# A change to a kernel

A Trainium2 kernel in raw Bass. Each change is traced through the code before it is run; then its result is given, and at the end why.

## The inputs

From the reference program:

~~~python
kernel_name = 'mk_hybrid_d1_jaxref_r4_30c344'
~~~

The reference program's inputs, by name, type and shape:

~~~text
L0_attn_a_x: float32 [16, 1024, 256]
L0_attn_a_log_Lam_real: float32 [64]
L0_attn_a_Lam_imag: float32 [64]
L0_attn_a_B_real: float32 [64, 256]
L0_attn_a_B_imag: float32 [64, 256]
L0_attn_a_C_real: float32 [256, 64]
L0_attn_a_C_imag: float32 [256, 64]
L0_attn_a_D: float32 [256]
L0_attn_a_log_dt: float32 [1]
L0_attn_a_W_out: float32 [256, 256]
L0_attn_a_b_out: float32 [256]
L0_attn_b_Wqkv: float32 [256, 768]
L0_attn_b_bqkv: float32 [768]
L0_attn_b_Wproj: float32 [256, 256]
L0_attn_b_bproj: float32 [256]
L0_ffn_cn_w1: float32 [256, 256]
L0_ffn_cn_b1: float32 [256]
L0_ffn_cn_w2: float32 [256, 128]
L0_ffn_cn_b2: float32 [128]
L0_ffn_cn_w3: float32 [128, 64]
L0_ffn_cn_b3: float32 [64]
L0_ffn_cn_w4: float32 [64, 1]
L0_ffn_cn_b4: float32 [1]
L0_ffn_gc_w1: float32 [256, 128]
L0_ffn_gc_b1: float32 [128]
L0_ffn_gc_w2: float32 [128, 64]
L0_ffn_gc_b2: float32 [64]
L0_ffn_gc_w3: float32 [64, 1]
L0_ffn_gc_b3: float32 [1]
L0_ffn_adaptive_range: float32 [1]
~~~

## The kernel

This version passes the check below. Parts that the changes do not touch are left out, as marked.

~~~python
from contextlib import ExitStack
import numpy as np
import concourse.bass as bass
from concourse import mybir
F32 = mybir.dt.float32
BF16 = mybir.dt.bfloat16
F32R = mybir.dt.float32r
I32 = mybir.dt.int32
ALU = mybir.AluOpType
ACT = mybir.ActivationFunctionType
AX = mybir.AxisListType
P = 128
D = 256
KT = D // P
L = 1024
CH = 512
TT = CH // P
NCH = L // CH
# ... lines 19 to 21 left out
class Chain:
    def __init__(self, eng, sem):
        self.eng, self.sem, self.n = eng, sem, 0
    def __call__(self, instruction):
        self.n += 1
        instruction.then_inc(self.sem, 1)
        self.eng.wait_ge(self.sem, self.n)
def make_identities(nc, sem, identf, identb):
    identity_zero, identity_one = sem("identity_zero"), sem("identity_one")
# ... lines 31 to 40 left out
def ssm_phase(nc, sem, identf, x, x1, log_lam, lam_imag, b_real, b_imag, c_real, c_imag, d_skip, log_dt,
              w_out, b_out, next_loads):
    N = log_lam.shape[0]
    n_chunks = x.shape[0] * NCH
# ... lines 45 to 48 left out
    with ExitStack() as ctx:
        def sb(name, shape, dt=F32):
            return ctx.enter_context(nc.sbuf_tensor("ssm_" + name, shape, dt))
        cos_t, sin_t = sb("cos", [P, L]), sb("sin", [P, L])
# ... lines 53 to 55 left out
        out_cos_w = sb("out_cos_w", [P, D])
        out_sin_w = sb("out_sin_w", [P, D])
# ... lines 58 to 64 left out
        xnT, xnT_lo = [[sb(f"{n}{k}", [P, KT, CH], F32R) for k in range(2)] for n in ("xnT", "xnT_lo")]
        y = [sb(f"y{k}", [P, TT, D]) for k in range(2)]
        stats = [sb(f"stats{k}", [P, TT, 6]) for k in range(2)]
        moments = [sb(f"moments{k}", [P, TT, 2]) for k in range(2)]
        rstd = [sb(f"rstd{k}", [P, TT]) for k in range(2)]
        var_eps = [sb(f"var_eps{k}", [P, TT]) for k in range(2)]
        carrier = sb("carrier", [1, 1])
        minus_half, eps = sb("minus_half", [P, TT]), sb("eps", [P, TT])
        u_cos, u_sin, u = sb("u_cos", [P, CH]), sb("u_sin", [P, CH]), sb("u", [P, CH])
# ... lines 74 to 86 stand in the diff
            pool.wait_ge(eps_added, n + 1)
            if old:
                pool.wait_ge(xn_ready, n - 1)
            nc.gpsimd.tensor_tensor(rstd[k][:, :], var_eps[k][:, :], minus_half[:, :], ALU.pow).then_inc(rstd_ready, 1)
        def normalise(dve, n, it, k, old):
            dve.wait_ge(x_loaded[k], 16 * it + 16)
# ... lines 93 to 102 left out
        def scale(dve, n, k, old):
# ... lines 104 to 106 left out
            for t in range(TT):
                last = nc.vector.tensor_scalar(xn[k][:, t, :], xt[k][:, t, :], moments[k][:, t, 0:1],
                                               rstd[k][:, t:t + 1], ALU.subtract, ALU.mult)
            last.then_inc(xn_ready, 1)
        def low(dve, n, k):
            for f in range(KT):
                dve.wait_ge(xnT_ready, KT * n + f + 1)
                nc.vector.tensor_tensor(xnT_lo[k][:, f, :], turned_ps[:, f, :], xnT[k][:, f, :],
                                        ALU.subtract).then_inc(xnT_lo_ready, 1)
        def evacuate(act, n, k, old):
            act.wait_ge(turned, KT * n + 1)
            if old:
                act.wait_ge(out_ready, n - 1)
            for f in range(KT):
                if f:
                    act.wait_ge(turned, KT * n + f + 1)
                nc.scalar.activation(xnT[k][:, f, :], turned_ps[:, f, :], ACT.Copy).then_inc(xnT_ready, 1)
# ... lines 124 to 132 left out
        with ExitStack() as pre:
            def sbp(name, shape, dt=F32):
                return pre.enter_context(nc.sbuf_tensor("ssm_pre_" + name, shape, dt))
# ... lines 136 to 150 left out
            names = ("columns_loaded", "loaded", "pool_step", "column_step", "dt_ready", "decay_ready", "bst_scaled", "w_turned",
                     "weights_step", "w_evacuated", "out_w_ready", "angle_ready", "cos_angle_ready",
                     "table_done", "steps_ready")
            (columns_loaded, loaded, pool_step, column_step, dt_ready, decay_ready, bst_scaled, w_turned, weights_step,
             w_evacuated, out_w_ready, angle_ready, cos_angle_ready, table_done, steps_ready) = [
                 sem("ssm_pre_" + n) for n in names]
# ... lines 157 to 172 left out
            with nc.Block() as block:
# ... lines 174 to 183 left out
                def _(pool):
                    step = Chain(pool, pool_step)
                    nc.gpsimd.memset(eps[:, :], EPS).then_inc(const_ready, 1)
                    nc.gpsimd.memset(minus_half[:, :], -0.5).then_inc(const_ready, 1)
# ... lines 188 to 195 left out
                    step(nc.gpsimd.tensor_scalar(col[:, 6:7], col[:, 5:6], -1.0, 0.0, ALU.mult, ALU.add))
                    nc.gpsimd.tensor_tensor(decay[:, :], euler[:, :], col[:, 6:7], ALU.pow).then_inc(decay_ready, 1)
                    pool.wait_ge(decay_ready, 1)
                    pool.wait_ge(const_ready, 2)
                    rstds(pool, 0, 0, False)
                @block.vector
                def _(dve):
# ... lines 203 to 212 left out
                    for i in range(3):
                        step(v.tensor_copy(bits[:, i:i + 1], rest))
                        step(v.tensor_copy(col[:, 8 + i:9 + i], bits[:, i:i + 1]))
                        step(v.tensor_tensor(col[:, 12 + i:13 + i], rest, col[:, 8 + i:9 + i], ALU.subtract))
# ... lines 217 to 220 left out
                    for i, (part, c) in enumerate(products):
                        step(v.tensor_scalar(col[:, 18:19], col[:, 8 + part:9 + part], c, None, ALU.mult))
                        step(v.tensor_scalar(col[:, 19:20], col[:, 18:19], ROUND, ROUND, ALU.add, ALU.subtract))
                        step(v.tensor_tensor(col[:, 20:21], col[:, 18:19], col[:, 19:20], ALU.subtract))
                        step(v.tensor_tensor(col[:, 21 + i:22 + i], col[:, total:total + 1], col[:, 20:21], ALU.add))
                        total = 21 + i
                    whole = col[:, total:total + 1]
                    step(v.tensor_scalar(col[:, 28:29], whole, ROUND, ROUND, ALU.add, ALU.subtract))
                    step(v.tensor_tensor(col[:, 29:30], whole, col[:, 28:29], ALU.subtract))
                    step(v.tensor_scalar(col[:, 30:31], col[:, 29:30], ROUND / 4096, ROUND / 4096, ALU.add, ALU.subtract))
                    step(v.tensor_tensor(col[:, 31:32], col[:, 29:30], col[:, 30:31], ALU.subtract))
# ... lines 232 to 238 left out
                    def fraction(dst, src):
                        step(v.tensor_scalar(tmp[:, :], src, ROUND, ROUND, ALU.add, ALU.subtract))
                        step(v.tensor_tensor(dst, src, tmp[:, :], ALU.subtract))
# ... lines 242 to 244 left out
                    step(v.scalar_tensor_tensor(out=ang[:, :], in0=steps[:, :], scalar=col[:, 31:32], in1=ang[:, :],
                                                op0=ALU.mult, op1=ALU.add))
                    step(v.tensor_scalar(tmp[:, :], ang[:, :], ROUND, ROUND, ALU.add, ALU.subtract))
                    v.tensor_tensor(ang[:, :], ang[:, :], tmp[:, :], ALU.subtract).then_inc(angle_ready, 1)
                    dve.wait_ge(w_turned, 1)
# ... lines 250 to 260 left out
                    step(v.tensor_scalar(steps[:, :], ang[:, :], 0.25, None, ALU.add))
                    step(v.tensor_scalar(tmp[:, :], steps[:, :], ROUND, ROUND, ALU.add, ALU.subtract))
                    v.tensor_tensor(steps[:, :], steps[:, :], tmp[:, :], ALU.subtract).then_inc(cos_angle_ready, 1)
                    low(dve, 0, 0)
                    dve.wait_ge(out_w_ready, 1)
                    weights = ((bu_parts, bu_w), (bu_turned_parts, bu_turned_w), (skip_parts, skip_w))
                    for parts, w in weights:
                        last = v.tensor_copy(parts[0][:, :, :], w[:, :, :])
                    step(last)
                    for parts, w in weights:
# ... lines 271 to 276 stand in the diff
                    act.wait_ge(angle_ready, 1)
                    nc.scalar.activation(sin_t[:, :], ang[:, :], ACT.Sin, scale=TWO_PI).then_inc(table_done, 1)
                    act.wait_ge(cos_angle_ready, 1)
                    nc.scalar.activation(cos_t[:, :], steps[:, :], ACT.Sin, scale=TWO_PI).then_inc(table_done, 1)
                    act.wait_ge(table_done, 2)
                @block.tensor
                def _(pe):
# ... lines 284 to 291 left out
                    last.then_inc(w_turned, 1)
# ... lines 293 to 295 left out
                    for m, lhs in enumerate((cl_cos, cl_sin)):
# ... lines 297 to 299 left out
        bu_ps = [ctx.enter_context(nc.psum_tensor(f"ssm_bu{k}", [P, 2, CH], F32)) for k in range(2)]
        out_ps = ctx.enter_context(nc.psum_tensor("ssm_out", [P, TT, D], F32))
        n_steps = n_chunks // 2
        with nc.Block() as block:
            @block.sync
            def _(sp):
                def load(n, k, old):
                    if old:
                        sp.wait_ge(xn_ready, n - 1)
                        sp.wait_ge(xb_ready, n - 1)
                    sp.dma_start(xt[k][:, :, :], xs[n]).then_inc(x_loaded[k], 16)
                def store(n, k):
                    sp.wait_ge(y_ready, n + 1)
# ... lines 313 to 320 left out
                for k in range(2):
                    sp.wait_ge(y_stored[k], 16 * 2)
                for dst, chunk, loaded in next_loads(x1s):
                    sp.dma_start(dst, chunk).then_inc(loaded, 16)
                for n in range(2 * (n_steps - 1) - 1, n_chunks):
                    store(n, n % 2)
                for k in range(2):
# ... lines 328 to 335 stand in the diff
                    if old:
                        pool.wait_ge(y_ready, n - 1)
                    nc.gpsimd.tensor_tensor(xb[k][:, :, :], xt[k][:, :, :],
                                            bias_row[:, :].unsqueeze(1).to_broadcast([P, TT, D]),
                                            ALU.add).then_inc(xb_ready, 1)
                residual_bias(0, 0, 0, False)
                chunk(1, 0, 1, False)
# ... lines 343 to 357 stand in the diff
                                                 ALU.mult, ALU.add).then_inc(w_ready, 1)
# ... lines 359 to 365 stand in the diff
                    dve.wait_ge(xb_ready, n + 1)
                    if old:
                        dve.wait_ge(y_stored[k], 16 * it)
                    nc.vector.tensor_tensor(y[k][:, :, :], out_ps[:, :, :], xb[k][:, :, :],
# ... lines 370 to 383 stand in the diff
                with dve.Fori(1, n_steps - 1) as it:
                    for k in range(2):
                        slot(2 * it + k, it, k, True, True)
                it = n_steps - 1
                slot(2 * it, it, 0, True, False)
# ... lines 389 to 398 stand in the diff
                    for f in range(KT):
                        pe.wait_ge(xnT_ready, KT * n + f + 1)
                        if old and f == 0:
                            pe.wait_ge(u_parts, n - 1)
                        for m, parts in enumerate((bu_parts, bu_turned_parts)):
                            for i in range(2):
                                pe.matmul(bu_ps[k][:, m, :], parts[i][:, f, :], xnT[k][:, f, :],
                                          start=(f == 0 and i == 0), stop=False)
                    for f in range(KT):
                        pe.wait_ge(xnT_lo_ready, KT * n + f + 1)
                        for m, parts in enumerate((bu_parts, bu_turned_parts)):
                            last = pe.matmul(bu_ps[k][:, m, :], parts[0][:, f, :], xnT_lo[k][:, f, :],
                                             start=False, stop=(f == KT - 1))
                    last.then_inc(bu_ready, 1)
# ... lines 413 to 424 stand in the diff
                project(0, 0, False)
                def slot(n, k, first, old):
                    turn(pe, n + 1, 1 - k, False)
                    project(n + 1, 1 - k, old or k == 1)
                    out(n, k, first)
                slot(0, 0, True, False)
# ... lines 431 to 436 left out
def ffn_semaphores(sem):
    names = ("stats_done moments_done eps_added rstd_ready std_ready z0_ready "
# ... lines 439 to 441 left out
             "prod_ready a_two_ready prods_ready b_pos_ready a_std_ready base_ready y_ready").split()
    return ([sem(f"ffn_x_loaded{c}") for c in range(2 * NCH)], [sem(f"ffn_y_stored{c}") for c in range(2 * NCH)],
            [sem("ffn_" + n) for n in names])
def ffn_phase(nc, sem, shared, start, name, identf, x1, x2, cn, gc, adaptive_range, early=None):
    HALF, QUARTER = D // 2, D // 4
    CHAINS = 2 * NCH
# ... lines 448 to 455 left out
    with ExitStack() as ctx:
        def sb(n, shape, dt=F32):
            return ctx.enter_context(nc.sbuf_tensor(name + n, shape, dt))
        def psum(n, shape):
            return ctx.enter_context(nc.psum_tensor(name + n, shape, F32))
        def sems(names):
            return [sem(name + n) for n in names.split()]
# ... lines 463 to 482 left out
        zT_hi, zT_lo = sb("zT_hi", [P, KT, CH], F32R), sb("zT_lo", [P, KT, CH], F32R)
        zT_hi_other, zT_lo_other = sb("zT_hi_other", [P, KT, CH], F32R), sb("zT_lo_other", [P, KT, CH], F32R)
        h1 = [sb(f"h1_{k}", [P, KT, CH]) for k in range(2)]
        h2 = [sb(f"h2_{k}", [P, CH]) for k in range(2)]
        h3 = sb("h3", [P, CH])
# ... lines 488 to 503 left out
        zT_ps = psum("zTp", [P, CH])
        uv_ps = [psum(f"uvp{k}", [P, 2 * D]) for k in range(2)]
        turned_ps = psum("turned", [P, KT, CH])
# ... lines 507 to 509 left out
        (stats_done, moments_done, eps_added, rstd_ready, std_ready, z0_ready,
# ... lines 511 to 513 left out
         prod_ready, a_two_ready, prods_ready, b_pos_ready, a_std_ready, base_ready, y_ready) = counted
        w1_loaded, loaded, const_ready, weights_rounded, weights_ready, columns_ready = sems(
            "w1_loaded loaded const_ready weights_rounded weights_ready columns_ready")
# ... lines 517 to 542 left out
        with nc.Block() as block:
            @block.sync
            def _(sp):
# ... lines 546 to 548 left out
                def store(it, c):
                    sp.wait_ge(y_ready, CHAINS * it + c + 1)
                    sp.dma_start(ys[CHAINS * (it - start) + c], y[c][:, :, :]).then_inc(y_stored[c], 16)
                with nc.allow_non_contiguous_dma(reason="a few short columns, once"):
# ... lines 553 to 558 left out
                    sp.wait_ge(const_ready, 6)
# ... lines 560 to 563 left out
                def step(it, s, first, second_last, last):
                    more = not second_last
                    if not first:
                        store(it - 1, 0)
                        store(it - 1, 1)
                    if more:
                        load(it + 2, 0)
                        load(it + 2, 1)
                    if not first:
                        store(it - 1, 2)
                        store(it - 1, 3)
                    if more:
                        load(it + 2, 2)
                        load(it + 2, 3)
# ... lines 578 to 583 left out
            def _(pool):
                g = nc.gpsimd
                g.memset(eps[:, :], EPS).then_inc(const_ready, 1)
                g.memset(minus_half[:, :], -0.5).then_inc(const_ready, 1)
                g.memset(ones2[:, :, :], 1.0).then_inc(const_ready, 1)
                g.memset(minus_ones2[:, :, :], -1.0).then_inc(const_ready, 1)
                g.memset(w4[:, :], 0.0).then_inc(const_ready, 1)
                g.memset(base_ones[:, :], 1.0).then_inc(const_ready, 1)
                pool.wait_ge(const_ready, 6)
                def rstds(it, s, c):
                    n = CHAINS * it + c
                    pool.wait_ge(moments_done, n + 1)
                    g.tensor_tensor(var_eps[:, :], of_batch(moments, it, c)[:, :, 1], eps[:, :], ALU.add).then_inc(eps_added, 1)
# ... lines 597 to 601 left out
                def after_two(it, j):
                    pool.wait_ge(coupling_ready, PAIRS * it + 2 + j + 1)
                    one, two = c_pos[0][j], c_pos[1][j]
                    g.tensor_tensor(b_two[j][:, :, :], one[:, :, :], two[:, :, :], ALU.add)
                    g.tensor_tensor(prod[:, :, :], one[:, :, :], two[:, :, :], ALU.mult).then_inc(prod_ready, 1)
                    pool.wait_ge(prod_ready, 2 * it + j + 1)
                    g.tensor_tensor(a_two[j][:, :, :], ones2[:, :, :], prod[:, :, :], ALU.subtract).then_inc(a_two_ready, 1)
                    pool.wait_ge(a_two_ready, 2 * it + j + 1)
                def base(it, s, j):
# ... lines 611 to 616 left out
                    g.tensor_tensor(a_three[:, :, :], a_two[j][:, :, :], prod_a[:, :, :], ALU.subtract)
                    g.tensor_tensor(b_pos[j][:, :, :], b_two[j][:, :, :], prod_b[:, :, :], ALU.add).then_inc(b_pos_ready, 1)
                    pool.wait_ge(b_pos_ready, n + 1)
                    for k in range(2):
                        g.tensor_tensor(a_std[j][:, :, k], a_three[:, :, k], of_batch(std, it, 2 * j + k)[:, :], ALU.add)
                    g.tensor_tensor(b_neg[j][:, :, :], b_pos[j][:, :, :], minus_ones2[:, :, :], ALU.mult).then_inc(a_std_ready, 1)
                    pool.wait_ge(a_std_ready, n + 1)
                    for k in range(2):
# ... lines 625 to 628 left out
                        for t in range(TT):
                            last = g.tensor_scalar(y[c][:, t, :], of_batch(z0, it, c)[:, t, :], a_std[j][:, t, k:k + 1],
                                                   of_batch(moments, it, c)[:, t, 0:1], ALU.mult, ALU.add)
                        last.then_inc(base_ready, 1)
                def step(it, s, first, second_last, last):
                    if first:
                        rstds(it + 1, 1 - s, 0)
                    if not last:
                        rstds(it + 1, 1 - s, 1)
                    if not first:
                        base(it - 1, 1 - s, 1)
                    if not last:
                        rstds(it + 1, 1 - s, 2)
                        rstds(it + 1, 1 - s, 3)
                    after_two(it, 0)
                    after_two(it, 1)
                    if not second_last:
                        rstds(it + 2, s, 0)
                    base(it, s, 0)
# ... lines 648 to 652 left out
            def _(dve):
# ... lines 654 to 672 left out
                def normalise(it, s, c):
                    before = it - len(z0[c])
                    if before >= start:
                        dve.wait_ge(y_ready, CHAINS * before + c + 1)
                    dve.wait_ge(rstd_ready, CHAINS * it + c + 1)
                    for t in range(TT):
                        last = v.tensor_scalar(of_batch(z0, it, c)[:, t, :], xt[c][:, t, :], of_batch(moments, it, c)[:, t, 0:1],
                                               rstd[c][:, t:t + 1], ALU.subtract, ALU.mult)
                    last.then_inc(z0_ready, 1)
                def low(it, c, f):
                    dve.wait_ge(zT_hi_ready, KT * (CHAINS * it + c) + f + 1)
                    v.tensor_tensor(zT_lo[:, f, :], zT_ps[:, :], zT_hi[:, f, :], ALU.subtract).then_inc(zT_lo_ready, 1)
                def low_at_start(c, f):
# ... lines 686 to 689 left out
                    v.tensor_tensor(lo[:, f, :], banks_at_start[c % 2][f], hi[:, f, :], ALU.subtract).then_inc(zT_lo_ready, 1)
                def couple(it, p):
                    g, i, j = PAIRS * it + p, p // 2, p % 2
                    if i == 0:
                        dve.wait_ge(global_ready, 3 * (it + 1))
                        v.tensor_scalar(kappa[:, j, 0:1], tanh_global[:, j:j + 1], ar_cols[:, 2:3], 0.1, ALU.mult,
                                        ALU.add).then_inc(kappa_pos, 1)
# ... lines 697 to 701 left out
                    if i == 0:
                        v.tensor_scalar(c_neg[j][:, :, :], tanh_token[:, :, :], ar_cols[:, 1:2], kappa[:, j, 1:2],
                                        ALU.mult, ALU.add)
                    v.tensor_scalar(c_pos[i][j][:, :, :], tanh_token[:, :, :], ar_cols[:, 0:1], kappa[:, j, 0:1],
                                    ALU.mult, ALU.add).then_inc(coupling_ready, 1)
                    dve.wait_ge(coupling_ready, g + 1)
                def rotate(s, m):
                    i, c, k, j = m // CHAINS, m % CHAINS, m % 2, m // 2 % 2
                    old, new = (uv0(s, c), uv1[c]) if i == 0 else (uv1[c], uv1[c])
                    for t in range(TT):
                        last = v.scalar_tensor_tensor(out=new[:, t, 0:D], in0=old[:, t, D:2 * D],
                                                      scalar=c_pos[i][j][:, t, k:k + 1], in1=old[:, t, 0:D],
                                                      op0=ALU.mult, op1=ALU.add)
                    last.then_inc(rotated, 1)
                def rotate_other(s, c):
                    k, j = c % 2, c // 2
                    old = uv0(s, c)
                    for t in range(TT):
                        last = v.scalar_tensor_tensor(out=uv1[c][:, t, D:2 * D], in0=old[:, t, 0:D],
                                                      scalar=c_neg[j][:, t, k:k + 1], in1=old[:, t, D:2 * D],
                                                      op0=ALU.mult, op1=ALU.add)
                    last.then_inc(rotated, 1)
                def finish(it, s, c):
# ... lines 725 to 734 left out
                    last.then_inc(y_ready, 1)
# ... lines 736 to 746 left out
                def step(it, s, first, second_last, last):
                    for m in range(SLOTS):
                        c = prepared_in(m)
                        if c is not None and not last and m != 2:
                            low(it + 1, c, m % 2)
                        if m == 0 and first:
                            measure(it + 1, 1 - s, 0)
                            normalise(it + 1, 1 - s, 0)
                        if m == 0 and not last:
                            measure(it + 1, 1 - s, 1)
                        if m == 0 and not first:
                            finish(it - 1, 1 - s, 0)
                        if m == 0 and not last:
                            low(it + 1, 0, 0)
                        if m == 0 and not first:
                            finish(it - 1, 1 - s, 1)
                        if m == 1 and not first:
                            behind(it - 1, 1 - s, PAIRS - 1)
                        if m == 1 and not last:
                            normalise(it + 1, 1 - s, 1)
                        if m in (4, 6) and not last:
                            measure(it + 1, 1 - s, m // 2)
                        if m in (4, 6) and not first:
                            finish(it - 1, 1 - s, m // 2)
                        if m in (5, 7) and not last:
                            normalise(it + 1, 1 - s, m // 2)
                        if m % 2 and m >= 3:
                            behind(it, s, (m - 3) // 2)
                        if m == 10 and not second_last:
                            measure(it + 2, s, 0)
                        if m == 11 and not second_last:
                            normalise(it + 2, s, 0)
# ... lines 779 to 812 left out
            def _(act):
                a = nc.scalar.activation
                def high(it, c, f, old):
# ... lines 816 to 818 left out
                    a(zT_hi[:, f, :], zT_ps[:, :], ACT.Copy, accum_out=sums[:, c, f:f + 1]).then_inc(zT_hi_ready, 1)
                def keep(it, s, c, t):
# ... lines 821 to 824 left out
                    a(uv0(s, c)[:, t, :], uv_ps[t % 2][:, :], ACT.Copy).then_inc(uv_free, 1)
# ... lines 826 to 860 left out
                def step(it, s, first, second_last, last):
                    for m in range(SLOTS):
                        old = not first or m >= 2
                        c = prepared_in(m) if not last else None
                        pair = (m - 3) // 2 if m % 2 and m >= 3 else None
                        if m % 2:
                            if pair is not None:
                                gelu3(it, pair, not first or pair > 0)
                            elif not first:
                                gelu3(it - 1, PAIRS - 1, True)
                            if m == 1:
                                context(it, 2)
                            if c is not None:
                                high(it + 1, c, 1, True)
                            gelu1(it, m, old)
                            gelu2(it, m - 1, not first or m >= 3)
                            if pair is not None:
                                tanh(it, pair, not first or pair > 0)
                            elif not first:
                                tanh(it - 1, PAIRS - 1, True)
                            if c is not None:
                                for t in range(TT):
                                    keep(it + 1, 1 - s, c, t)
                        else:
                            if c is not None:
                                high(it + 1, c, 0, True)
                            if m:
                                gelu2(it, m - 1, not first or m >= 3)
                            elif not first:
                                gelu2(it - 1, SLOTS - 1, True)
                            if m == 0:
                                context(it, 0)
                            gelu1(it, m, old)
                            if m == 0:
                                context(it, 1)
# ... lines 896 to 915 left out
            def _(pe):
# ... lines 917 to 928 left out
                def products(it, c, tiles, first, parts):
                    pe.wait_ge(zT_lo_ready, KT * (CHAINS * it + c + 1))
                    for t in tiles:
                        n, cols = TT * (CHAINS * it + c) + t, slice(t * P, (t + 1) * P)
                        if not first or t >= 2:
                            pe.wait_ge(uv_free, n - 1)
                        terms = [(parts[0], wuv_hi), (parts[0], wuv_lo), (parts[1], wuv_hi)]
# ... lines 936 to 994 left out
                def step(it, s, first, second_last, last):
                    for m in range(SLOTS):
                        c = prepared_in(m) if not last else None
                        pair = (m - 3) // 2 if m % 2 and m >= 3 else None
                        if m % 2:
                            if pair is not None:
                                layer3(it, pair, first and pair == 0)
                            elif not first:
                                layer3(it - 1, PAIRS - 1, False)
                            if m == 1:
                                context(it, 2, first)
                            if c is not None:
                                turn_z(it + 1, 1 - s, c, 1, False)
                            turn(it, s, m, False)
                            layer2(it, m - 1, first and m == 1)
                            if m == 1:
                                pe.wait_ge(global_ready, 3 * (it + 1))
                            if pair is not None:
                                layer4(it, pair, first and pair == 0)
                            elif not first:
                                layer4(it - 1, PAIRS - 1, False)
                            if c is not None:
                                both_products(it + 1, c)
                        else:
                            if c is not None:
                                turn_z(it + 1, 1 - s, c, 0, False)
                            if m:
                                layer2(it, m - 1, False)
                            elif not first:
                                layer2(it - 1, SLOTS - 1, False)
                            if m == 0:
                                context(it, 0, first)
                            turn(it, s, m, first and m == 0)
                            if m == 0:
                                context(it, 1, first)
# ... lines 1030 to 1051 left out
def attention_phase(nc, sem, identf, identb, x2, x3, wqkv, bqkv, wproj, bproj, qk_scratch, v_scratch):
# ... lines 1053 to 1104 left out
        before = X_PROLOGUE + sum(x_count(i) for i in range(b)) if isinstance(b, int) else \
# ... lines 1106 to 1115 left out
    with ExitStack() as ctx:
        def sb(n, shape, dt=F32):
            return ctx.enter_context(nc.sbuf_tensor("att_" + n, shape, dt))
        def psum(n, shape):
            return ctx.enter_context(nc.psum_tensor("att_" + n, shape, F32))
# ... lines 1121 to 1153 left out
        x_loaded = [sem(f"att_x_loaded{s}") for s in range(2)]
        v_loaded = [sem(f"att_v_loaded{s}") for s in range(2)]
        res_loaded = [sem(f"att_res_loaded{k}") for k in range(2)]
        out_stored = [sem(f"att_out_stored{k}") for k in range(2)]
        tail_loaded = [sem(f"att_tail_loaded{r}") for r in range(4)]
        max_moved = [sem(f"att_max_moved{k}") for k in range(2)]
        side_staged = [sem(f"att_staged{k}") for k in range(2)]
        laid_out = [sem(f"att_laid_out{k}") for k in range(2)]
        side_stored = [sem(f"att_stored{k}") for k in range(2)]
        (low_free, v_free, wq_loaded, loaded, const_ready, zero_max, weights_ready, mask_zero, mask_ready, above_ready, rounded, split_done, stats_done, moments_done, eps_added, rstd_ready,
         xn_ready, x_full, x_free, hi_ready, parts_ready, v_ready, v_stored, s1_full, s1_free, row_max_ready,
         row_max_turned, s2_full, exp_done, pv_done, o_free, recip_ready, bias_added, tail_full, y_done, yT_done, out_added) = [sem("att_" + n) for n in (
# ... lines 1166 to 1200 left out
        with nc.Block() as block:
            @block.sync
            def _(sp):
# ... lines 1204 to 1297 left out
                sp.wait_ge(const_ready, 2)
# ... lines 1299 to 1307 left out
                sp.wait_ge(const_ready, 4)
# ... lines 1309 to 1329 left out
            def _(pool):
# ... lines 1331 to 1333 left out
                g.memset(staged[0][:, :, :], 0.0).then_inc(const_ready, 1)
                g.memset(staged[1][:, :, :], -1.0).then_inc(const_ready, 1)
                def rstds(hb):
                    pool.wait_ge(moments_done, hb + 1)
                    g.tensor_tensor(var_eps[:, :], moments[:, :, 1], eps[:, :], ALU.add).then_inc(eps_added, 1)
# ... lines 1339 to 1347 left out
                def split(hb, j, index):
                    n = 6 * (hb - 3) + j
                    k = n % len(full)
                    pool.wait_ge(x_free, index + 1 - X_PROLOGUE)
                    if j < KT:
                        high, low = xnT[0][:, j, :], xnT[1][:, j, :]
                    else:
                        high, low = parts[:, j - KT, 0, :], parts[:, j - KT, 1, :]
                        pool.wait_ge(side_stored[(j - KT) // 2], 32 * hb)
                    g.tensor_copy(high, full[k][:, :]).then_inc(rounded, 1)
                    pool.wait_ge(rounded, n + 1)
                    g.tensor_tensor(low, full[k][:, :], high.bitcast(F32), ALU.subtract).then_inc(split_done, 1)
# ... lines 1360 to 1375 left out
                def make_above():
# ... lines 1377 to 1386 left out
                    for s in range(2):
                        g.memset(vs[s][:, :, HD:HD + 1], 1.0).then_inc(const_ready, 1)
                    pool.wait_ge(const_ready, 4)
# ... lines 1390 to 1410 left out
                def v_bias(hb, e, index):
# ... lines 1412 to 1415 left out
                    g.tensor_tensor(v_tok[:, 2 * e:2 * e + 2, :], v_tok[:, 2 * e:2 * e + 2, :],
                                    bv_row[:, :].unsqueeze(1).to_broadcast([P, 2, D]), ALU.add).then_inc(v_ready, 1)
                def bias(b, r):
                    pool.wait_ge(res_loaded[r % 2], 32 * b + 16 * (r // 2 + 1))
                    g.tensor_tensor(x_res[r % 2][:, :, :], x_res[r % 2][:, :, :],
                                    bp_row[:, :].unsqueeze(1).to_broadcast([P, 2, D]), ALU.add).then_inc(bias_added, 1)
# ... lines 1422 to 1464 left out
                for r in range(4):
                    pool.wait_ge(tail_loaded[r], 16)
                    g.tensor_tensor(tail_res[r], tail_res[r], bp_row[:, :].unsqueeze(1).to_broadcast([P, 2, D]),
                                    ALU.add).then_inc(bias_added, 1)
            @block.vector
            def _(dve):
# ... lines 1471 to 1501 left out
                def low(hb, j, index):
                    dve.wait_ge(hi_ready, 6 * hb + j + 1)
                    bank, freed = x_bank(index), low_free
                    if j < KT:
                        v.tensor_tensor(xnT[1][:, j, :], bank[:, :], xnT[0][:, j, :], ALU.subtract).then_inc(freed, 1)
                    else:
                        j -= KT
                        v.scalar_tensor_tensor(out=parts[:, j, 1, :], in0=bank[:, :], scalar=b_qk[:, j:j + 1],
                                               in1=parts[:, j, 0, :], op0=ALU.add, op1=ALU.subtract).then_inc(parts_ready, 1)
# ... lines 1511 to 1549 left out
                def add(b, r, index):
                    dve.wait_ge(x_full, index + 1)
                    dve.wait_ge(bias_added, 4 * b + r + 1)
                    v.tensor_tensor(x_res[r % 2][:, :, :], x_ps[:, :].rearrange("p (t d) -> p t d", t=2),
                                    x_res[r % 2][:, :, :], ALU.add).then_inc(x_free, 1)
# ... lines 1555 to 1592 left out
                v.tensor_tensor(wq[1][:, :, D:3 * D], wq_raw[:, :, D:3 * D], wq[0][:, :, D:3 * D],
                                ALU.subtract).then_inc(weights_ready, 1)
# ... lines 1595 to 1623 left out
                for r in range(4):
                    dve.wait_ge(tail_full, 7 + r)
                    dve.wait_ge(bias_added, 4 * (NB - 1) + r + 1)
                    v.tensor_tensor(tail_res[r], tail_out[r][:, :].rearrange("p (t d) -> p t d", t=2), tail_res[r],
                                    ALU.add).then_inc(out_added, 1)
            @block.scalar
            def _(act):
# ... lines 1631 to 1640 left out
                def project(hb, j, index):
                    bank = x_bank(index)
                    act.wait_ge(x_full, index + 1)
                    if j < 6 and index >= X_PROLOGUE:
# ... lines 1645 to 1647 left out
                        if j < KT:
                            a(full[n % len(full)][:, :], bank[:, :], ACT.Copy).then_inc(x_free, 1)
# ... lines 1650 to 1652 left out
                    elif j < KT:
                        a(xnT[0][:, j, :], bank[:, :], ACT.Copy).then_inc(hi_ready, 1)
# ... lines 1655 to 1659 left out
                    else:
# ... lines 1661 to 1663 left out
                        a(v_tok[:, 2 * e:2 * e + 2, :], bank[:, :].rearrange("p (t d) -> p t d", t=2),
                          ACT.Copy).then_inc(v_free if index < X_PROLOGUE else x_free, 1)
                def turned(r, index):
                    act.wait_ge(x_full, index + 1)
                    a(yT[r % 2][:, :, :], x_ps[:, :].rearrange("p (k n) -> p k n", k=KT), ACT.Copy).then_inc(x_free, 1)
                def evacuate(quad, e, heads_index):
# ... lines 1670 to 1672 left out
                    a(o_sb[:, e, :], o_ps[:, :], ACT.Copy).then_inc(o_free, 1)
# ... lines 1674 to 1701 left out
                for r in range(4):
                    act.wait_ge(tail_full, 3 + r)
                    a(tail_yT[r], tail_turned[r][:, :].rearrange("p (k n) -> p k n", k=KT), ACT.Copy).then_inc(yT_done, 1)
            @block.tensor
            def _(pe):
# ... lines 1707 to 1717 left out
                def diagonals(unit, end):
                    cols, col = [], 0
# ... lines 1720 to 1787 left out
                def project(hb, s, j, index):
# ... lines 1789 to 1805 left out
                    elif j < 6:
                        cols = slice((j - 2) * P, (j - 1) * P)
# ... lines 1808 to 1915 left out
def mixed_layer(nc, ins, out):
# ... lines 1917 to 1921 left out
    with ExitStack() as ctx:
        def sem(name):
            return ctx.enter_context(nc.semaphore(name))
        identf = ctx.enter_context(nc.sbuf_tensor("identf", [P, P], F32))
        identb = ctx.enter_context(nc.sbuf_tensor("identb", [P, P], BF16))
        make_identities(nc, sem, identf, identb)
        ffn_shared = ffn_semaphores(sem)
        with ExitStack() as first:
            early = [first.enter_context(nc.sbuf_tensor(f"ffn1_x{c}", [P, TT, D], F32)) for c in range(2 * NCH)]
            ssm_phase(nc, sem, identf, x, x1, *ssm,
                      lambda chunks: [(early[c][:, :, :], chunks[c], ffn_shared[0][c]) for c in range(2 * NCH)])
            ffn_phase(nc, sem, ffn_shared, 0, "ffn1_", identf, x1, x2, coupling, global_context, adaptive_range, early)
        attention_phase(nc, sem, identf, identb, x2, x3, *attention, qk_scratch, v_scratch)
        ffn_phase(nc, sem, ffn_shared, x.shape[0] // 2, "ffn2_", identf, x3, out, coupling, global_context, adaptive_range)
# ... lines 1936 to 1957 left out
~~~

## The check

Each version is built for the chip and then run in the instruction-level simulator with its race detector on. The run must end, and the outputs must be finite and agree with the reference within bounds. A version can fail by a data race, a semaphore race, a deadlock, NaN or inf, wrong values, a read of memory that it has not written, or a refusal by the build. The simulator fills memory that was never written with NaN and refuses most reads of bytes that still belong to an earlier tile.

## Change 1, to the kernel above

~~~diff
--- before.py
+++ after.py
@@ -74,13 +74,15 @@
         w = [sb(f"w{k}", [P, CH]) for k in range(2)]
         w_cos = [sb(f"w_cos{k}", [P, CH]) for k in range(2)]
         w_sin = [sb(f"w_sin{k}", [P, CH]) for k in range(2)]
+        w_hi, w_lo = [[sb(f"{n}{k}", [P, 2, CH], F32R) for k in range(2)] for n in ("w_hi", "w_lo")]
+        out_parts = [sb(f"out_p{i}", [P, 2, D], F32R) for i in range(2)]
         turned_ps = ctx.enter_context(nc.psum_tensor("ssm_turned", [P, KT, CH], F32))
         x_loaded = [sem(f"ssm_x_loaded{k}") for k in range(2)]
         y_stored = [sem(f"ssm_y_stored{k}") for k in range(2)]
         (stats_done, moments_done, eps_added, rstd_ready, xn_ready, turned, xnT_ready, xnT_lo_ready, bu_ready, u_parts, u_ready,
-         w_ready, w_turned, out_ready, xb_ready, y_ready, const_ready) = [sem("ssm_" + n) for n in (
+         w_ready, w_turned, w_hi_ready, w_lo_ready, out_ready, xb_ready, y_ready, const_ready) = [sem("ssm_" + n) for n in (
              "stats_done", "moments_done", "eps_added", "rstd_ready", "xn_ready", "turned", "xnT_ready", "xnT_lo_ready", "bu_ready",
-             "u_parts", "u_ready", "w_ready", "w_turned", "out_ready", "xb_ready", "y_ready", "const_ready")]
+             "u_parts", "u_ready", "w_ready", "w_turned", "w_hi_ready", "w_lo_ready", "out_ready", "xb_ready", "y_ready", "const_ready")]
         def rstds(pool, n, k, old):
             pool.wait_ge(moments_done, n + 1)
             nc.gpsimd.tensor_tensor(var_eps[k][:, :], moments[k][:, :, 1], eps[:, :], ALU.add).then_inc(eps_added, 1)
@@ -271,6 +273,13 @@
                         v.tensor_tensor(parts[1][:, :, :], w[:, :, :], parts[0][:, :, :], ALU.subtract)
                     v.tensor_copy(out_cos_w[:, :], m_ps[:, 0, 0:D])
                     step(v.tensor_copy(out_sin_w[:, :], m_ps[:, 1, 0:D]))
+                    turns = (out_cos_w, out_sin_w)
+                    for m, turn_w in enumerate(turns):
+                        last = v.tensor_copy(out_parts[0][:, m, :], turn_w[:, :])
+                    step(last)
+                    for m, turn_w in enumerate(turns):
+                        last = v.tensor_tensor(out_parts[1][:, m, :], turn_w[:, :], out_parts[0][:, m, :], ALU.subtract)
+                    step(last)
                 @block.scalar
                 def _(act):
                     evacuate(act, 0, 0, False)
@@ -328,8 +337,18 @@
                     sp.wait_ge(y_stored[k], 16 * n_steps)
             @block.gpsimd
             def _(pool):
+                def add_parts(n):
+                    pool.wait_ge(u_parts, n + 1)
+                    nc.gpsimd.tensor_tensor(u[:, :], u_cos[:, :], u_sin[:, :], ALU.add).then_inc(u_ready, 1)
+                def split(n, k):
+                    for m, turned_w in enumerate((w_cos[k], w_sin[k])):
+                        pool.wait_ge(w_hi_ready, 2 * n + m + 1)
+                        nc.gpsimd.tensor_tensor(w_lo[k][:, m, :], turned_w[:, :], w_hi[k][:, m, :].bitcast(F32),
+                                                ALU.subtract).then_inc(w_lo_ready, 1)
                 def chunk(n, it, k, old):
                     rstds(pool, n, k, old)
+                    add_parts(n - 1)
+                    split(n - 1, 1 - k)
                     residual_bias(n, it, k, old)
                 def residual_bias(n, it, k, old):
                     pool.wait_ge(x_loaded[k], 16 * it + 16)
@@ -343,15 +362,18 @@
                 with pool.Fori(1, n_steps) as it:
                     for k in range(2):
                         chunk(2 * it + k, it, k, True)
+                add_parts(n_chunks - 1)
+                split(n_chunks - 1, 1)
             @block.vector
             def _(dve):
+                def turn_back(n, k):
+                    cos_k, sin_k = cos_t[:, k * CH:(k + 1) * CH], sin_t[:, k * CH:(k + 1) * CH]
+                    dve.wait_ge(bu_ready, n + 1)
+                    dve.wait_ge(u_ready, n)
+                    nc.vector.tensor_tensor(u_cos[:, :], bu_ps[k][:, 0, :], cos_k, ALU.mult)
+                    nc.vector.tensor_tensor(u_sin[:, :], bu_ps[k][:, 1, :], sin_k, ALU.mult).then_inc(u_parts, 1)
                 def scan(n, k, old):
                     cos_k, sin_k = cos_t[:, k * CH:(k + 1) * CH], sin_t[:, k * CH:(k + 1) * CH]
-                    dve.wait_ge(bu_ready, n + 1)
-                    nc.vector.tensor_tensor(u_cos[:, :], bu_ps[k][:, 0, :], cos_k, ALU.mult)
-                    nc.vector.tensor_tensor(u_sin[:, :], bu_ps[k][:, 1, :], sin_k, ALU.mult).then_inc(u_parts, 1)
-                    dve.wait_ge(u_parts, n + 1)
-                    nc.vector.tensor_tensor(u[:, :], u_cos[:, :], u_sin[:, :], ALU.add).then_inc(u_ready, 1)
                     dve.wait_ge(u_ready, n + 1)
                     nc.vector.tensor_tensor_scan(w[k][:, :], decay[:, 0:1].to_broadcast([P, CH]), u[:, :],
                                                  w[1 - k][:, CH - 1:CH] if k else 0.0,
@@ -359,7 +381,7 @@
                     dve.wait_ge(w_ready, n + 1)
                     if old:
                         dve.wait_ge(out_ready, n - 1)
-                    nc.vector.tensor_tensor(w_cos[k][:, :], w[k][:, :], cos_k, ALU.mult)
+                    nc.vector.tensor_tensor(w_cos[k][:, :], w[k][:, :], cos_k, ALU.mult).then_inc(w_turned, 1)
                     nc.vector.tensor_tensor(w_sin[k][:, :], w[k][:, :], sin_k, ALU.mult).then_inc(w_turned, 1)
                 def residual(n, it, k, old):
                     dve.wait_ge(out_ready, n + 1)
@@ -370,14 +392,19 @@
                                             ALU.add).then_inc(y_ready, 1)
                 normalise(dve, 1, 0, 1, False)
                 scale(dve, 1, 1, False)
+                dve.wait_ge(bu_ready, 1)
+                cos_0, sin_0 = cos_t[:, 0:CH], sin_t[:, 0:CH]
+                nc.vector.tensor_tensor(u_cos[:, :], bu_ps[0][:, 0, :], cos_0, ALU.mult)
+                nc.vector.tensor_tensor(u_sin[:, :], bu_ps[0][:, 1, :], sin_0, ALU.mult).then_inc(u_parts, 1)
                 scan(0, 0, False)
                 def slot(n, it, k, old, more):
                     low(dve, n + 1, 1 - k)
                     if more:
                         normalise(dve, n + 2, it + 1, k, True)
-                    scan(n + 1, 1 - k, old or k == 1)
+                    turn_back(n + 1, 1 - k)
                     if more:
                         scale(dve, n + 2, k, True)
+                    scan(n + 1, 1 - k, old or k == 1)
                     residual(n, it, k, old)
                 slot(0, 0, 0, False, True)
                 slot(1, 0, 1, False, True)
@@ -389,10 +416,17 @@
                 residual(2 * it + 1, it, 1, True)
             @block.scalar
             def _(act):
+                def round_turned(n, k):
+                    for m, turned_w in enumerate((w_cos[k], w_sin[k])):
+                        act.wait_ge(w_turned, 2 * n + m + 1)
+                        nc.scalar.activation(w_hi[k][:, m, :], turned_w[:, :], ACT.Copy).then_inc(w_hi_ready, 1)
                 evacuate(act, 1, 1, False)
+                round_turned(0, 0)
                 with act.Fori(1, n_steps) as it:
                     for k in range(2):
                         evacuate(act, 2 * it + k, k, True)
+                        round_turned(2 * it + k - 1, 1 - k)
+                round_turned(n_chunks - 1, 1)
             @block.tensor
             def _(pe):
                 def project(n, k, old):
@@ -413,12 +447,13 @@
                 def out(n, k, first):
                     if not first:
                         pe.wait_ge(y_ready, n)
-                    pe.wait_ge(w_turned, n + 1)
+                    pe.wait_ge(w_lo_ready, 2 * n + 2)
                     for t in range(TT):
                         cols = slice(t * P, (t + 1) * P)
                         terms = [(xnT[k][:, f, cols], skip_parts[i][:, f, :]) for f in range(KT) for i in range(2)]
                         terms += [(xnT_lo[k][:, f, cols], skip_parts[0][:, f, :]) for f in range(KT)]
-                        terms += [(w_cos[k][:, cols], out_cos_w[:, :]), (w_sin[k][:, cols], out_sin_w[:, :])]
+                        terms += [(w_hi[k][:, m, cols], out_parts[i][:, m, :]) for m in range(2) for i in range(2)]
+                        terms += [(w_lo[k][:, m, cols], out_parts[0][:, m, :]) for m in range(2)]
                         for i, (lhs, rhs) in enumerate(terms):
                             last = pe.matmul(out_ps[:, t, :], lhs, rhs, start=(i == 0), stop=(i == len(terms) - 1))
                     last.then_inc(out_ready, 1)
~~~

### Trace

1. Hunks in order.
- Buffers: adds `w_hi`, `w_lo` (two each of [P, 2, 512] F32R), `out_parts` (two of [P, 2, 256] F32R) and the semaphores `w_hi_ready`, `w_lo_ready`.
- Setup DVE: splits `out_cos_w`/`out_sin_w` into `out_parts`.
- Pool: adds `add_parts` (writes `u`, increments `u_ready`) and `split` (writes `w_lo`), both called in `chunk` and at the tail.
- DVE: `turn_back` is separated from `scan`; the add of `u` leaves DVE; the `w_cos` multiply also increments `w_turned`; the slot order changes.
- ACT: `round_turned` writes `w_hi` after each `evacuate`.
- PE: `out` waits for `w_lo_ready` at 2n+2 and uses six split terms in place of two.

2. Space and operands. Four 4096-byte buffers plus two 2048-byte buffers add 20 KiB per partition. The total cannot be formed from the printed lines. `w_lo` is written by Pool from SBUF operands only, so the ban on GpSimd touching PSUM is respected. F32R outputs of ACT and Pool already occur in `xnT` and in the attention `split`. No refusal is visible.

3. `out_parts` setup. `step(v.tensor_copy(out_sin_w...))` waits before the copies; `step(last)` waits between high and low; a final `step(last)` ends them. PE reads them only in the next Block.

4. `u`, `u_cos`, `u_sin`. Could Pool overwrite `u` while scan n-1 reads it? `add_parts(n)` waits for `u_parts` n+1, incremented by `u_sin` of n. DVE issues that after scan n-1, which is followed by `dve.wait_ge(w_ready, ...)`. Closed. Could DVE overwrite `u_cos` under Pool's add? `turn_back(n)` has `dve.wait_ge(u_ready, n)`, which is the add of n-1. Closed. The prologue's copy for chunk 0 needs no such wait. The removed `dve.wait_ge(u_parts, n + 1)` served an add that is now Pool's, where `pool.wait_ge(u_parts, n + 1)` stands.

5. Does the new Pool order hang? Chunk 0: DVE does `u_parts`=1, Pool `chunk(1)` does `rstds(1)`, then the add (`u_ready`=1), then DVE scans. Slot 0: `low(1)`, `normalise(2)`, `turn_back(1)`; Pool must finish `split(0)`, which needs ACT after `evacuate(1)`, which needs PE `turn(1)`, which comes before `out(0)`. Then `rstds(2)` has `moments_done` 3, and `scale(2)` and `scan(1)` go on. Middle n: `scan(n+1)` needs `add_parts(n+1)`, behind `residual_bias(n+1)`, which needs `y_ready` n, from slot n-1. Last: the tail calls `add_parts(n_chunks - 1)`, `split(n_chunks - 1, 1)` and `round_turned(n_chunks - 1, 1)` supply the final scan and `out`. No cycle in the printed lines; the SP load order is partly left out.

6. Which semaphore is `w_turned`? The first tuple binds it to `sem("ssm_w_turned")`. Later in the same function, under `with ExitStack() as pre:`, the tuple `(columns_loaded, ..., bst_scaled, w_turned, weights_step, ...) = [sem("ssm_pre_" + n) for n in names]` binds the same Python name again. A `with` opens no scope, so every later use, including the main Block's, means `ssm_pre_w_turned`. In the setup Block PE does `last.then_inc(w_turned, 1)` and DVE does `dve.wait_ge(w_turned, 1)`. So the main Block starts with the value 1. No printed line clears it or restores the name.

7. How does the old kernel survive that offset? Its `out(n)` waited `w_turned` n+1, met already after chunk n-1. But `out(n)` follows `project(n+1)`, which waits for `xnT_lo_ready` from `low(n+1)`, issued by DVE after scan n. The last `out` waits for `y_ready` at n_chunks-1, from a residual issued after the last scan. The early wait was covered by other edges.

8. Is the new reader on ACT covered likewise? `round_turned(n, k)` waits `act.wait_ge(w_turned, 2 * n + m + 1)`. With the offset, `w_cos` of n raises the value to 2n+2 and `w_sin` of n to 2n+3. For n=0, m=0 the wait is 1: already met. For n=0, m=1 it is 2: met when `w_cos[0]` completes, not `w_sin[0]`. In general the m=0 wait 2n+1 is met by `w_sin` of n-1.

9. Does another edge order ACT? Before `round_turned(0, 0)` ACT runs `evacuate(act, 1, 1, False)`, which waits for `turned` at 3 and 4. PE `turn(1)` depends on `scale(dve, 1, 1, False)`, which DVE issues before `u_cos`, `u_sin`, Pool's add, the scan and the `w_cos` multiply. So nothing on ACT depends on the multiply. Middle: `evacuate(n+1)` needs `turned` of n+1, from `scale(n+1)`, which the new slot issues ahead of `scan(n)`; its `out_ready` n concerns chunk n-1. Also unordered. At the tail, `round_turned(n_chunks - 1, 1)` waits one short as well.

10. Consequence. DVE's write `nc.vector.tensor_tensor(w_cos[k][:, :], w[k][:, :], cos_k, ALU.mult)` and ACT's read in `nc.scalar.activation(w_hi[k][:, m, :], turned_w[:, :], ACT.Copy)` have no path between them. At n=0 the read can also meet bytes never written; later it can take chunk n-2's data.

11. Remaining new accesses. `w_lo_ready` and `w_hi_ready` start at 0 and are not rebound, so `split` waits properly for ACT, and `out` for `split`. Reuse of `w_hi[k]` cannot rest on `w_turned` alone, but `evacuate(n+1)` waits for `out_ready` n, past `out(n-2)`; the last `evacuate` gives n_chunks-2, enough as well.

12. Ranking. The missing order between DVE's `w_cos`/`w_sin` writes and ACT's rounding holds on every schedule, from the first chunk; a read of unwritten bytes is its timing-dependent effect. The setup increment is separated from the main Block, so the count itself is steady rather than contested. The forecast is a data race on `w_cos[0]`, with NaN or an unwritten read as the next likeliest report.

Verdict before the run: it fails with a data race (chance of passing: 5 in 100).

### Result

The version read memory that it had not written, or went out of bounds.

~~~text
RuntimeError: Attempt to read data for sbuf tensor ssm_w_cos0 (id: 55) accessed memory that's uninitialized
~~~

## Trying a fix

Steps 6, 8 and 9 found this fault: `ssm_w_cos0` in the message is `w_cos[0]`, read by `round_turned(0, 0)` on the setup count of `ssm_pre_w_turned`. A separate Python name for the main semaphore restores every count, leaving the setup's left-out lines alone.

~~~diff
--- before.py
+++ after.py
@@ -81,5 +81,5 @@
         y_stored = [sem(f"ssm_y_stored{k}") for k in range(2)]
         (stats_done, moments_done, eps_added, rstd_ready, xn_ready, turned, xnT_ready, xnT_lo_ready, bu_ready, u_parts, u_ready,
-         w_ready, w_turned, w_hi_ready, w_lo_ready, out_ready, xb_ready, y_ready, const_ready) = [sem("ssm_" + n) for n in (
+         w_ready, w_rotated, w_hi_ready, w_lo_ready, out_ready, xb_ready, y_ready, const_ready) = [sem("ssm_" + n) for n in (
              "stats_done", "moments_done", "eps_added", "rstd_ready", "xn_ready", "turned", "xnT_ready", "xnT_lo_ready", "bu_ready",
              "u_parts", "u_ready", "w_ready", "w_turned", "w_hi_ready", "w_lo_ready", "out_ready", "xb_ready", "y_ready", "const_ready")]
@@ -382,6 +382,6 @@
                     if old:
                         dve.wait_ge(out_ready, n - 1)
-                    nc.vector.tensor_tensor(w_cos[k][:, :], w[k][:, :], cos_k, ALU.mult).then_inc(w_turned, 1)
-                    nc.vector.tensor_tensor(w_sin[k][:, :], w[k][:, :], sin_k, ALU.mult).then_inc(w_turned, 1)
+                    nc.vector.tensor_tensor(w_cos[k][:, :], w[k][:, :], cos_k, ALU.mult).then_inc(w_rotated, 1)
+                    nc.vector.tensor_tensor(w_sin[k][:, :], w[k][:, :], sin_k, ALU.mult).then_inc(w_rotated, 1)
                 def residual(n, it, k, old):
                     dve.wait_ge(out_ready, n + 1)
@@ -419,5 +419,5 @@
                 def round_turned(n, k):
                     for m, turned_w in enumerate((w_cos[k], w_sin[k])):
-                        act.wait_ge(w_turned, 2 * n + m + 1)
+                        act.wait_ge(w_rotated, 2 * n + m + 1)
                         nc.scalar.activation(w_hi[k][:, m, :], turned_w[:, :], ACT.Copy).then_inc(w_hi_ready, 1)
                 evacuate(act, 1, 1, False)
~~~

`w_rotated` starts at 0 and only the two DVE multiplies raise it, so 2n+1 means `w_cos` and 2n+2 means `w_sin` of chunk n. The stricter wait adds no cycle: `scan(n)` needs nothing from `round_turned(n)`. No space is added. Left-out main lines that use the old name would be the chief risk, with a fault hidden by the early stop next; both look small. Chance of passing: 88 in 100.

The patched version passed the check.

The run confirms the counts, the order of DVE, ACT and PE under the check and the left-out lines' indifference to the new name; the patched version was not run on a chip. The patch cures the fault and gives up nothing of the change. Its three hunks were tested only together. The patch rested on no left-out main line using the old name, which the try named as its chief risk. No other place needs mending.

## Why change 1 failed

The deciding rule is Python name binding plus a count left by the setup, and it comes from the code; the message gives only the symptom. Before the change, `project(n+1)` waiting for `xnT_lo_ready`, and `y_ready` for the last chunk, covered the early wait. A chip could be harmed too: the Trainium skill's overview page says that engines run in parallel and synchronize only through semaphores, so ACT could round stale bytes.

The trace in hindsight. Step 12 went wrong; steps 6, 8 and 9 found the cause. It ranked "the missing order between DVE's `w_cos`/`w_sin` writes and ACT's rounding" as a race on every schedule, and called the unwritten read its "timing-dependent effect". It assumed that the race report comes first. Step 9's own chain pointed elsewhere: after the scale that frees ACT, DVE still has two multiplies over PSUM, a wait for Pool's add, a scan and the `w_cos` multiply, while ACT needs PE's turn and two copies. `w_cos[0]` had no earlier writer, so the first read was most likely of unwritten bytes, which the check lists as a failure of its own. How the checker orders the two reports is not printed.

Step 10 also limited the unwritten read to n=0: `w_cos[1]` has no earlier writer at n=1 either, so data of chunk n-2 can be met only from n=2. Step 8's arithmetic holds on recount, and the patched version passed with the waits unchanged in their numbers.

To carry over. When a change adds a wait on an existing semaphore name, check whether that name is rebound earlier in the same Python function and what count the other use left. If the guarded buffer has no earlier writer, weigh an unwritten read as well as a race report.
